# A change to a kernel

A Trainium2 kernel in raw Bass. Each change is traced through the code before it is run; then its result is given, and at the end why.

## The inputs

From the reference program:

~~~python
kernel_name = 'mk_perceiver_d2_seqx_r2_3ed189'
~~~

The reference program's inputs, by name, type and shape:

~~~text
x: float32 [8, 64, 512]
ctx_768: float32 [8, 1601, 384]
mask_BxS2_bk0: bool [8, 1601]
mask_BxS_bf1: bool [8, 64]
mask_BxS2_bf1: bool [8, 1601]
L0_xattn_ln_x_g: float32 [384]
L0_xattn_ln_x_b: float32 [384]
L0_xattn_ln_l_g: float32 [512]
L0_xattn_ln_l_b: float32 [512]
L0_xattn_qn_g: float32 [64]
L0_xattn_kn_g: float32 [64]
L0_xattn_Wq: float32 [512, 512]
L0_xattn_Wkv: float32 [1024, 384]
L0_xattn_Wlkv: float32 [1024, 512]
L0_xattn_Wo: float32 [512, 512]
L0_xattn_bo: float32 [512]
L0_attn_qkv_w: float32 [512, 1536]
L0_attn_qkv_b: float32 [1536]
L0_attn_out_w: float32 [512, 512]
L0_attn_out_b: float32 [512]
L0_ffn_Wg_s: float32 [1024, 512]
L0_ffn_Wu_s: float32 [1024, 512]
L0_ffn_Wd_s: float32 [512, 1024]
L0_ffn_Wg: float32 [8, 1024, 512]
L0_ffn_Wu: float32 [8, 1024, 512]
L0_ffn_Wd: float32 [8, 512, 1024]
L0_ffn_Wr: float32 [8, 512]
L0_ffn_rb: float32 [8]
L1_xattn_Wq: float32 [512, 128]
L1_xattn_Wk: float32 [384, 128]
L1_xattn_Wv: float32 [384, 512]
L1_xattn_W_film_in: float32 [512, 1024]
L1_xattn_b_film_in: float32 [1024]
L1_xattn_W_film_out: float32 [512, 1024]
L1_xattn_b_film_out: float32 [1024]
L1_xattn_g_norm_in: float32 [512]
L1_xattn_b_norm_in: float32 [512]
L1_xattn_g_norm_out: float32 [512]
L1_xattn_b_norm_out: float32 [512]
L1_xattn_g_ffn: float32 [512]
L1_xattn_b_ffn: float32 [512]
L1_xattn_W1: float32 [512, 2048]
L1_xattn_b1: float32 [2048]
L1_xattn_W2: float32 [2048, 512]
L1_xattn_b2: float32 [512]
L1_xattn_log_dt: float32 [512]
L1_xattn_A_re: float32 [512, 64]
L1_xattn_A_im: float32 [512, 64]
L1_xattn_C_re: float32 [512, 64]
L1_xattn_C_im: float32 [512, 64]
L1_xattn_D_skip: float32 [512]
L1_xattn_mod_gate: float32 []
L1_attn_wq: float32 [512, 512]
L1_attn_wk: float32 [512, 32]
L1_attn_wv: float32 [512, 32]
L1_attn_wo: float32 [512, 512]
L1_ffn_Wr: float32 [512, 8]
L1_ffn_W1: float32 [8, 512, 2048]
L1_ffn_W2: float32 [8, 2048, 512]
~~~

## The kernel

This version passes the check below. Parts that the changes do not touch are left out, as marked.

~~~python
from contextlib import ExitStack
import numpy as np
import concourse.bass as bass
from concourse import mybir
ALU = mybir.AluOpType
ACT = mybir.ActivationFunctionType
AXX = mybir.AxisListType.X
F32 = mybir.dt.float32
F32R = mybir.dt.float32r
BF16 = mybir.dt.bfloat16
U8 = mybir.dt.uint8
P = 128
NB, SEQ, D = 8, 64, 512
TOK = NB * SEQ
NT = TOK // P
KD = D // P
CTX, DC = 1601, 384
# ... lines 18 to 23 left out
MASKED = -1e30
FIRST = 1
class Steps:
    def __init__(self, eng, sem, base=0):
        self.eng, self.sem, self.n, self.base = eng, sem, 0, base
    def did(self, ins):
        ins.then_inc(self.sem, 1)
        self.n += 1
    def wait(self):
        self.eng.wait_ge(self.sem, self.base + self.n)
# ... lines 34 to 49 left out
class Stage:
# ... lines 51 to 60 left out
    def sb(self, name, shape, dt=F32):
        return self.ctx.enter_context(self.nc.sbuf_tensor(f"{self.name}_{name}", shape, dt))
    def ps(self, name, shape, dt=F32):
        return self.ctx.enter_context(self.nc.psum_tensor(f"{self.name}_{name}", shape, dt))
    def sem(self, name):
        self.sems.append(self.nc.alloc_semaphore(f"{self.name}_{name}"))
        return self.sems[-1]
# ... lines 68 to 76 left out
class Norm:
# ... lines 78 to 84 left out
        self.own, self.inverted = s.sem(f"{name}_own"), s.sem(f"{name}_inverted")
    def on_vector(self, dve, src, dst, turn=0):
# ... lines 87 to 93 left out
        dve.reciprocal(self.rstd[:], self.rstd[:]).then_inc(self.inverted, 1)
        dve.wait_ge(self.inverted, turn + 1)
        for t in range(n):
            dve.tensor_scalar(dst[:, t, :], src[:, t, :], self.mv[:, t, 0:1], self.rstd[:, t:t + 1],
                              ALU.subtract, ALU.mult).then_inc(self.normed, 1)
# ... lines 99 to 108 left out
def transpose_tokens(pe, turned_psum, src, ident, ready, filled, drained=None, n=NT):
    pe.wait_ge(*ready)
# ... lines 111 to 116 left out
def xattn0(g):
# ... lines 118 to 134 left out
    with Stage(nc, "a") as s:
# ... lines 136 to 170 left out
        top = s.sb("top", [P, 2, 2])
        shared_top = s.sb("shared_top", [P, 2, 2])
        total = s.sb("total", [P, 2, 2])
# ... lines 174 to 203 left out
        means_full, centred = s.sem("means_full"), s.sem("centred")
# ... lines 205 to 210 left out
        scores_full, scores_out = s.sem("scores_full"), s.sem("scores_out")
# ... lines 212 to 250 left out
        def _(sp):
# ... lines 252 to 282 left out
            sp.wait_ge(centred, KC)
# ... lines 284 to 297 left out
            sp.wait_ge(scores_full, NB * PAIRS)
# ... lines 299 to 311 left out
        def _(pool):
# ... lines 313 to 327 left out
            for b in range(NB):
# ... lines 329 to 332 left out
                pool.tensor_scalar(mask[:], mask8[:, b % 2, :], MASKED, -MASKED, ALU.mult, ALU.add).then_inc(mask_ready, 1)
                pool.wait_ge(mask_ready, b + 1)
                if b >= 1:
                    pool.wait_ge(scores_full, PAIRS * b)
# ... lines 337 to 341 left out
            pool.tensor_tensor(g.x[:], g.x[:], bo[:].unsqueeze(1).to_broadcast([P, NT, D]), ALU.add).then_inc(x_biased, 1)
        @block.vector
        def _(dve):
# ... lines 345 to 386 left out
            def take_scores(b, p):
# ... lines 388 to 390 left out
                dve.wait_ge(scores_full, n + 1)
                for h in range(2):
                    if n >= 2:
                        dve.wait_ge(turned_probs, 4 * (n - 2) + 3 + h)
                    dve.tensor_tensor_reduce(out=probs[:, n % 2 * 2 + h, :].rearrange("p (c n) -> p c n", c=2),
                                             in0=sc[h][:, :, 0:BANK], in1=mask[:].rearrange("p (c n) -> p c n", c=2),
                                             scale=1.0, scalar=3e38, op0=ALU.add, op1=ALU.min,
                                             accum_out=top[:, n % 2, h:h + 1]).then_inc(scores_out, 1)
# ... lines 399 to 430 left out
            def put_latent_v(t):
                dve.wait_ge(latent_v_full, t + 1)
                dve.wait_ge(v_bias_out, 1)
                dve.tensor_tensor(latent_v[:, t, :], head_bank(t), v_bias[:], ALU.subtract).then_inc(latent_v_out, 1)
# ... lines 435 to 448 left out
            for k in range(KC):
                dve.tensor_tensor(wk_centred[:, k, :], wk[:, k, :], sc[0][:, 1, :], ALU.subtract).then_inc(centred, 1)
# ... lines 451 to 490 left out
        def _(act):
# ... lines 492 to 501 left out
            def square(b, t):
# ... lines 503 to 511 left out
            def put_keys(b, t):
                n, m = CT * b + t, size(t)
                act.wait_ge(turned_keys, n + 1)
                act.activation(k_T[:, :, t * P:t * P + m], turned[t % 2][:, :, 0:m], ACT.Copy).then_inc(keys_out, 1)
# ... lines 516 to 520 left out
            def put_second(b, p, q):
# ... lines 522 to 525 left out
                act.activation(probs_place(2 * p + 1, q), probs_bank(1, q), ACT.Copy).then_inc(second_out, 1)
# ... lines 527 to 533 left out
            def put_back(n):
# ... lines 535 to 546 left out
                act.activation(mixed_T[:, n % 2, :, :], turned_mix, ACT.Copy).then_inc(back_out, 1)
# ... lines 548 to 559 left out
            def put_queries(n):
# ... lines 561 to 565 left out
                else:
                    act.activation(dst[:, :, t * P:(t + 1) * P], turned_bank(n), ACT.Copy).then_inc(q_out, 1)
            def put_v_bias():
                act.wait_ge(v_bias_full, 1)
                act.activation(v_bias[:], head_bank(0), ACT.Copy).then_inc(v_bias_out, 1)
                act.wait_ge(v_bias_full, 2)
                act.activation(v_bias_T[:], head_bank(1)[:, 0:4], ACT.Copy).then_inc(v_bias_out, 1)
# ... lines 573 to 651 left out
        def _(pe):
# ... lines 653 to 660 left out
            def project(b, t):
# ... lines 662 to 670 left out
                cols = slice(t % 2 * P, (t % 2 + 1) * P)
# ... lines 672 to 686 left out
            def scores(b, p):
# ... lines 688 to 696 left out
                for c in range(2):
                    for h in range(2):
                        r = slice(h * SEQ, (h + 1) * SEQ)
# ... lines 700 to 704 left out
                last.then_inc(scores_full, 1)
            def swap_tops(n):
                pe.wait_ge(scores_out, 2 * n + 2)
                side_free()
                pe.matmul(side[:, DC:DC + 2], swap[:], top[:, n % 2, :], start=True, stop=True).then_inc(swapped, 1)
                wrote["swaps"] += 1
            def add_totals(n):
                pe.wait_ge(exped, 2 * n + 2)
                side_free()
                pe.matmul(side[:, DC + 2:DC + 4], both[:], total[:, n % 2, :], start=True, stop=True
# ... lines 715 to 750 left out
            for k in range(KC):
                last = pe.matmul(sc[0][:, 0, :], bias[:, k:k + 1].to_broadcast([P, P]), wk[:, k, :], start=(k == 0),
# ... lines 753 to 759 left out
            pe.wait_ge(centred, KC)
# ... lines 761 to 789 left out
            def bias_of_values():
                pe.wait_ge(wv_early_in, 16)
                pe.wait_ge(heads_made, 2 * NT - 1)
                for k in range(KC):
                    last = pe.matmul(head_bank(0), bias[:, k:k + 1].to_broadcast([P, P]), wv_early[:, k, :],
# ... lines 795 to 812 left out
            def output_heads(p):
# ... lines 814 to 821 left out
                for k in range(KC):
                    for h in range(2):
                        at = (2 * p + h) * SEQ
                        pe.matmul(out[h], wv[:, k, at:at + SEQ], mixed_place(k, 2 * p + h), start=(k == 0), stop=False,
                                  skip_group_check=True)
                for odd in range(2):
                    r = slice(odd * SEQ, (odd + 1) * SEQ)
                    for b in range(odd, NB, 2):
                        for h in range(2):
                            at = slice((2 * p + h) * SEQ, (2 * p + h + 1) * SEQ)
                            last = pe.matmul(out[h][:, b * SEQ:(b + 1) * SEQ], latent_v[r, b // 2, at],
                                             latent_probs[r, b // 2, at], start=False, stop=(b == NB - 1),
                                             skip_group_check=True)
# ... lines 835 to 850 left out
            for b in range(NB):
# ... lines 852 to 891 left out
                scores(b, 0)
                some(4)
                swap_tops(n)
                for p in range(PAIRS):
                    if p + 1 < PAIRS:
                        scores(b, p + 1)
# ... lines 898 to 919 left out
                if p + 1 < PAIRS:
                    for t in range(3):
                        mix_tile(n + 1, t)
                turn_mix(n)
                if p + 1 < PAIRS:
                    for t in range(3, 7):
                        mix_tile(n + 1, t)
                output_heads(p)
                if p + 1 < PAIRS:
                    for t in range(7, CT):
                        mix_tile(n + 1, t)
                output_tokens(p)
def causal_attention(g, name, w_dram, n_k, rope, v_dram, v_cols, wo_dram, bias_dram, scale):
    nc, d = g.nc, g.dram
    H, HD = 16, 32
    NQK = 4 + n_k
    NPROJ = NQK * (2 if rope else 1)
    with Stage(nc, name) as s:
        w = s.sb("w", [P, KD, NPROJ * P])
# ... lines 939 to 952 stand in the diff
            half = s.sb("half", [P, TOK])
            cos = s.sb("cos", [P, TOK])
            sin = s.sb("sin", [P, TOK])
        else:
# ... lines 957 to 970 stand in the diff
        block = s.block()
        R_PROJ = NT
        R_V = R_PROJ + NPROJ
        R_TILE = R_V + NT
        R_Y = R_TILE + 4 * NT
        W_HALVES = 2
        SIDE_IN = 16 * (2 if rope else 3)
        @block.sync
        def _(sp):
            sp.dma_start(w[:, 0:KD // 2, :], d[w_dram][:, 0:KD // 2, :]).then_inc(qk_in, 16)
            if rope:
                sp.dma_start(cos[:], d["rope_cos"]).then_inc(side_in, 16)
                sp.dma_start(sin[:], d["rope_sin"]).then_inc(side_in, 16)
            else:
                sp.dma_start(bias[:], d[bias_dram + "_qk"]).then_inc(side_in, 16)
                sp.dma_start(bias_v[:], rows(d[bias_dram + "_v"])).then_inc(side_in, 16)
                sp.dma_start(bias_o[:], rows(d[bias_dram + "_o"])).then_inc(side_in, 16)
            sp.dma_start(wo[:], d[wo_dram]).then_inc(o_in, 16)
            sp.wait_ge(v_ready, 1)
            sp.dma_start(v_swapped[0:SEQ, :, :], v[SEQ:P, :, :]).then_inc(v_moved, 16)
# ... lines 991 to 1005 stand in the diff
                                   ALU.add).then_inc(biased, 1)
        @block.vector
        def _(dve):
            own = Steps(dve, dve_own)
            norm.on_vector(dve, g.x, g.hn)
            dve.wait_ge(side_in, SIDE_IN)
            if rope:
                for n in range(NQK):
                    u = R_PROJ + 2 * n
                    dve.wait_ge(ring_full, u + 1)
                    own.did(dve.tensor_tensor(qk_T[:, n, :], flat(ring[u % 4]), cos[:], ALU.mult))
                    own.wait()
                    dve.sem_inc(ring_out, 1)
                    dve.wait_ge(ring_full, u + 2)
                    own.did(dve.tensor_tensor(half[:], flat(ring[(u + 1) % 4]), sin[:], ALU.mult))
                    own.wait()
                    dve.sem_inc(ring_out, 1)
                    dve.tensor_tensor(qk_T[:, n, :], qk_T[:, n, :], half[:], ALU.add).then_inc(heads_ready, 1)
                    dve.wait_ge(heads_ready, n + 1)
            else:
                for n in range(NQK):
                    u = R_PROJ + n
                    dve.wait_ge(ring_full, u + 1)
# ... lines 1029 to 1035 stand in the diff
                if rope:
                    own.did(dve.tensor_copy(v[:, t, :], part))
                else:
# ... lines 1039 to 1073 stand in the diff
                dve.wait_ge(ring_full, R_Y + t + 1)
                dve.tensor_tensor(g.x[:, t, :], flat(ring[(R_Y + t) % 4]), g.x[:, t, :], ALU.add).then_inc(x_out, 1)
        @block.scalar
        def _(act):
            act.dma_start(w[:, KD // 2:KD, :], d[w_dram][:, KD // 2:KD, :]).then_inc(qk_in, 16)
            act.dma_start(wv[:], d[v_dram]).then_inc(v_in, 16)
            norm.on_scalar(act, g.eps[:])
            for t in range(NT):
                act.wait_ge(ring_full, t + 1)
# ... lines 1083 to 1090 stand in the diff
                    exponentiate(t + 1)
                if t >= 2:
                    act.wait_ge(ring_full, R_TILE + 4 * (t - 2) + 4)
                for j in range(2):
                    u = R_TILE + 4 * t + j
                    act.wait_ge(ring_full, u + 1)
                    act.activation(probs_T[:, t % 2, 4 * j:4 * j + 4, :], ring[u % 4][:],
                                   ACT.Copy).then_inc(ring_out, 1)
                u = R_TILE + 4 * t + 2
                act.wait_ge(ring_full, u + 2)
                for cp in range(2):
                    act.activation(o_T[:, cp::2, t * P:(t + 1) * P], ring[(u + cp) % 4][:, 0:2, :],
                                   ACT.Copy).then_inc(ring_out, 1)
        @block.tensor
        def _(pe):
            pe.wait_ge(norm.normed, NT)
            for t in range(NT):
                for k in range(KD):
                    last = pe.transpose(ring[t][:, k, :], g.hn[:, t, k * P:(k + 1) * P], g.ident[:])
                last.then_inc(ring_full, 1)
            pe.wait_ge(qk_in, 16 * W_HALVES)
            for n in range(NPROJ):
                u = R_PROJ + n
                pe.wait_ge(ring_out, max(u - 3, NT))
                col = (n // 2 + n % 2 * NQK) if rope else n
                for k in range(KD):
# ... lines 1117 to 1123 stand in the diff
                for k in range(KD):
# ... lines 1125 to 1136 stand in the diff
                        for b in range(2):
                            rows_b = slice(b * SEQ, b * SEQ + SEQ)
# ... lines 1139 to 1156 stand in the diff
                pe.wait_ge(ring_out, u)
                if t == 0:
                    pe.wait_ge(v_moved, 32)
                for half_c in range(2):
                    for i in range(4):
                        for b in range(2):
                            for cp in range(2):
                                h = (2 * half_c + cp) * 4 + i
                                at = slice(cp * SEQ, cp * SEQ + SEQ)
                                tok = slice(b * SEQ, b * SEQ + SEQ)
                                cols = slice(h * HD, (h + 1) * HD) if v_cols > HD else slice(0, HD)
                                values = v if cp == b else v_swapped
                                last = pe.matmul(ring[(u + cp) % 4][i * HD:(i + 1) * HD, half_c, tok],
                                                 values[at, t, cols], probs_T[at, t % 2, 2 * i + half_c, tok],
                                                 start=True, stop=True)
                last.then_inc(ring_full, 2)
            pe.wait_ge(ring_out, R_Y)
            for t in range(NT):
                pe.wait_ge(o_in, 16)
# ... lines 1176 to 1179 left out
                last.then_inc(ring_full, 1)
def flat(bank):
    return bank[:].rearrange("p k n -> p (k n)")
E_N = 8
TOP = 2
def choose(dve, own, probs, above, equal, before, rank, chosen):
    mine = probs[:].unsqueeze(3).to_broadcast([P, NT, E_N, E_N])
    other = probs[:].unsqueeze(2).to_broadcast([P, NT, E_N, E_N])
    own.did(dve.tensor_tensor(above[:], other, mine, ALU.is_gt))
    own.did(dve.tensor_tensor(equal[:], other, mine, ALU.is_equal))
    own.wait()
    flat_equal = equal[:].rearrange("p t e f -> p t (e f)")
    own.did(dve.tensor_tensor(flat_equal, flat_equal, before[:].unsqueeze(1).to_broadcast([P, NT, E_N * E_N]),
# ... lines 1193 to 1196 left out
    own.did(dve.tensor_reduce(rank[:], above[:], AXX, ALU.add))
# ... lines 1198 to 1202 left out
def shared_and_routed_experts(g):
# ... lines 1204 to 1223 left out
    for u, (t, c) in enumerate(order):
        for part in range(2):
            key = (owner(t), c, part)
            if key not in wide_of:
                wide_of[key] = len(wide_first)
# ... lines 1229 to 1231 left out
            wide_last[wide_of[key]] = u
        key = (owner(t), c)
        if key not in down_of:
            down_of[key] = len(down_first)
# ... lines 1236 to 1238 left out
        down_last[down_of[key]] = u
# ... lines 1240 to 1243 left out
    for u in range(UNITS + 2):
        if 1 <= u <= UNITS:
            uses.append(("hidden", u - 1))
# ... lines 1247 to 1250 left out
    with Stage(nc, "c") as s:
# ... lines 1252 to 1255 left out
        before = s.sb("before", [P, E_N * E_N])
# ... lines 1257 to 1279 left out
        hidden = s.sb("hidden", [P, 2, D])
# ... lines 1281 to 1283 left out
        picked = ss.tmp[:].rearrange("p a b -> p (a b)").rearrange("p (n d) -> p n d", d=D)
        gate_up = [s.ps(f"gate_up{i}", [P, D]) for i in range(4)]
        turn = [s.ps(f"turn{i}", [P, KD, P]) for i in range(2)]
        y = [s.ps(f"y{i}", [P, D]) for i in range(2)]
# ... lines 1288 to 1290 left out
        ones_made, zeroed, cleared = s.sem("ones_made"), s.sem("zeroed"), s.sem("cleared")
# ... lines 1292 to 1313 left out
        def _(sp):
# ... lines 1315 to 1318 left out
            sp.wait_ge(zeroed, 1)
            sp.dma_start(g.dispatch_dram.rearrange("(n p) d -> p n d", p=P),
                         y_rows[:, 0, :].unsqueeze(1).to_broadcast([P, ROUTED, D])).then_inc(cleared, 16)
# ... lines 1322 to 1360 left out
        def _(pool):
            pool.memset(y_rows[:, 0, :], 0.0).then_inc(zeroed, 1)
            pool.memset(ones[:], 1.0).then_inc(ones_made, 1)
            pool.wait_ge(ones_made, 1)
            pool.affine_select(out=lower[:], in_=ones[:], compare_op=ALU.is_ge, fill=0.0, base=-1, pattern=[[1, P]],
                               channel_multiplier=-1).then_inc(ones_made, 1)
# ... lines 1367 to 1376 left out
            for t in range(NT):
                for k in range(TOP):
                    pool.indirect_dma_start(out=picked[:, t * TOP + k, :], out_offset=None, in_=g.y_dram[:, :],
# ... lines 1380 to 1382 left out
        def _(dve):
            own = Steps(dve, dve_own)
            norm.on_vector(dve, g.x, g.hn)
            def choose_experts():
                dve.wait_ge(probs_ready, 1)
                choose(dve, own, probs, above, equal, before, chosen, weight[:])
                dve.sem_inc(chosen_ready, 1)
            def make_slots():
                dve.wait_ge(counted, 1)
                total = y[1][:, NT * E_N:2 * NT * E_N].rearrange("p (t e) -> p t e", t=NT)
# ... lines 1393 to 1395 left out
                for t in range(NT):
                    own.did(dve.tensor_tensor(count[:, t + 1, :], count[:, t, :], total[:, t, :], ALU.add))
# ... lines 1398 to 1406 left out
                dve.sem_inc(count_out, 1)
                pairs = above[:, 0, :, :]
                own.did(dve.tensor_tensor(pairs, before[:].rearrange("p (e f) -> p e f", e=E_N),
                                          over[:].unsqueeze(1).to_broadcast([P, E_N, E_N]), ALU.mult))
                own.wait()
                own.did(dve.tensor_reduce(over_before[:], pairs, AXX, ALU.add))
# ... lines 1413 to 1418 left out
                own.did(dve.scalar_tensor_tensor(out=moved, in0=place[:], scalar=P - 0.5,
                                                 in1=step[:].unsqueeze(1).to_broadcast([P, NT, E_N]), op0=ALU.is_gt,
                                                 op1=ALU.mult))
                own.did(dve.tensor_tensor(place[:], place[:], table[:, E_N:2 * E_N].unsqueeze(1)
                                          .to_broadcast([P, NT, E_N]), ALU.add))
# ... lines 1424 to 1428 left out
                own.did(dve.tensor_reduce(slot_f[:, 0, :], place[:], AXX, ALU.max))
                own.did(dve.tensor_reduce(slot_f[:, 1, :], place[:], AXX, ALU.add))
                own.wait()
                own.did(dve.tensor_tensor(slot_f[:, 1, :], slot_f[:, 1, :], slot_f[:, 0, :], ALU.subtract))
# ... lines 1433 to 1435 left out
                own.did(dve.tensor_tensor(later, over_end[0:1, :].unsqueeze(1).to_broadcast([1, OVER, E_N]),
                                          table[0:1, 2 * E_N:].rearrange("p (j e) -> p j e", j=OVER), ALU.is_le))
                own.wait()
                own.did(dve.tensor_reduce(expert_f[:], later, AXX, ALU.add))
# ... lines 1440 to 1442 left out
                dve.sem_inc(experts_ready, 1)
            def make_shares():
                for k in range(TOP):
                    mine = equal[:, :, k, :]
# ... lines 1447 to 1457 left out
            dve.tensor_tensor(probs[:], y[0][:, 0:NT * E_N].rearrange("p (t e) -> p t e", t=NT),
                              bias[:].unsqueeze(1).to_broadcast([P, NT, E_N]), ALU.add).then_inc(biased, 1)
            choose_experts()
            for u in range(UNITS + 2):
                if u < UNITS:
                    dve.wait_ge(silu_ready, u + 1)
                    dve.wait_ge(wide_done, u + 1)
                    if u >= 2:
                        dve.wait_ge(turn_full, use_of["hidden", u - 2] + 1)
# ... lines 1467 to 1487 left out
        def _(act):
            norm.on_scalar(act, g.eps[:])
            for t in range(NT):
                act.wait_ge(head_full, t + 1)
                act.activation(g.hT[:, :, t * P:(t + 1) * P],
                               gate_up[t][:].rearrange("p (k n) -> p k n", k=KD), ACT.Copy).then_inc(head_out, 1)
            def rows_turned(t):
# ... lines 1495 to 1498 left out
                act.activation(h_rows[:, t % 3], turn[n % 2][:], ACT.Copy).then_inc(rows_out, 1)
# ... lines 1500 to 1502 left out
            for u in range(UNITS + 2):
# ... lines 1504 to 1508 left out
                if 1 <= u <= UNITS:
# ... lines 1510 to 1513 left out
                    act.activation(hidden_T[:, (u - 1) % 2], turn[n % 2][:], ACT.Copy).then_inc(hidden_out, 1)
# ... lines 1515 to 1519 left out
                for t in range(FRONT, TILES - BACK):
                    if last_unit[t] + 2 == u:
# ... lines 1522 to 1525 left out
                        act.activation(y_rows[:, j % 2, :], y[t % 2][:], ACT.Copy).then_inc(y_copied, 1)
# ... lines 1527 to 1613 left out
def capacity_experts(g):
    nc, d = g.nc, g.dram
    F = 2048
    FC = F // P
    CAP = -(-TOK * TOP * 5 // (4 * E_N))
# ... lines 1619 to 1626 left out
    with Stage(nc, "f") as s:
# ... lines 1628 to 1630 left out
        before = s.sb("before", [P, E_N * E_N])
# ... lines 1632 to 1652 left out
        hidden = s.sb("hidden", [P, FC, CAP])
# ... lines 1654 to 1669 left out
        turned_full, turned_out, routed, centred = (s.sem("turned_full"), s.sem("turned_out"), s.sem("routed"),
                                                    s.sem("centred"))
# ... lines 1672 to 1677 left out
        ring_full, ring_out = s.sem("ring_full"), s.sem("ring_out")
# ... lines 1679 to 1685 left out
        def _(sp):
            def load_w1(n):
                if n >= CHUNKS:
                    e, c = divmod(n - CHUNKS, 2)
                    sp.wait_ge(ring_full, e * N_RING + W1_READ[c])
                sp.dma_start(w1[:, n % CHUNKS], d["L1_ffn_W1"][n // 2, n % 2]).then_inc(w1_in[n % CHUNKS], 16)
            def load_w2(n):
                if n >= CHUNKS:
                    e, c = divmod(n - CHUNKS, 2)
                    sp.wait_ge(ring_full, e * N_RING + W2_READ[c])
# ... lines 1696 to 1716 left out
        def _(pool):
# ... lines 1718 to 1721 left out
            pool.affine_select(out=earlier[:], in_=earlier[:], compare_op=ALU.is_gt, fill=0.0, base=0,
                               pattern=[[P, NT], [-1, TOK]], channel_multiplier=1).then_inc(pool_own, 1)
# ... lines 1724 to 1745 left out
        def _(dve):
# ... lines 1747 to 1754 left out
            dve.tensor_tensor(probs[:], logits, stat[:].unsqueeze(2).to_broadcast([P, NT, E_N]),
                              ALU.subtract).then_inc(centred, 1)
# ... lines 1757 to 1764 left out
            dve.sem_inc(gates_ready, 1)
            def place_tokens(e):
# ... lines 1767 to 1770 left out
                for t in range(NT):
                    mine = gate[:, t, e:e + 1]
# ... lines 1773 to 1784 left out
            def take_tokens(e):
# ... lines 1786 to 1794 left out
                dve.sem_inc(tokens_ready, 1)
# ... lines 1796 to 1801 left out
            def find_slots():
                mine = place[:].rearrange("p e t -> p t e")
# ... lines 1804 to 1835 left out
        def _(act):
            act.dma_start(numbers[:], d["token_numbers"]).then_inc(r_in, 16)
            norm.on_scalar(act, g.eps[:])
            for t in range(NT):
                act.wait_ge(turned_full, t + 1)
                act.activation(g.hT[:, :, t * P:(t + 1) * P], acc[t][:].rearrange("p (k n) -> p k n", k=KD),
                               ACT.Copy).then_inc(turned_out, 1)
            act.wait_ge(centred, 1)
            act.activation(probs[:], probs[:], ACT.Exp).then_inc(exped, 1)
            act.wait_ge(r_in, 80)
            act.activation(gate[:, :, E_N], numbers[:], ACT.Copy).then_inc(numbered, 1)
            act.wait_ge(pool_own, 1)
            act.dma_start(g.y_dram[0:1, :], zero[:]).then_inc(zero_stored, 16)
            for e in range(E_N):
                act.wait_ge(rows_full, e + 1)
                act.activation(gate_rows[:, e, :], acc[e % NT][:], ACT.Copy).then_inc(rows_out, 1)
            def put_hidden(e, n):
                lo, hi = TRIPLES[n]
                use = e * N_RING + n
                act.wait_ge(ring_full, use + 1)
                act.activation(hidden[:, lo:hi, :], ring[use % 3][:, 0:(hi - lo) * CAP]
                               .rearrange("p (m n) -> p m n", m=hi - lo), ACT.Relu).then_inc(ring_out, 1)
            def put_y_T(e, j):
                lo, hi = DOWN[j]
                use = e * N_RING + len(TRIPLES) + j
                act.wait_ge(ring_full, use + 1)
                if e >= 1:
                    act.wait_ge(y_full, 2 * e)
                act.activation(y_T[:, lo:hi, :], ring[use % 3][:, 0:(hi - lo) * CAP]
                               .rearrange("p (m n) -> p m n", m=hi - lo), ACT.Copy).then_inc(ring_out, 1)
# ... lines 1866 to 1889 left out
        def _(pe):
# ... lines 1891 to 1931 left out
            def wide(e, n):
# ... lines 1933 to 1936 left out
                if use >= 3:
                    pe.wait_ge(ring_out, use - 2)
# ... lines 1939 to 1947 left out
                last.then_inc(ring_full, 1)
            def down(e, j):
                lo, hi = DOWN[j]
                use = e * N_RING + len(TRIPLES) + j
                pe.wait_ge(ring_out, max(use - 2, e * N_RING + len(TRIPLES)))
# ... lines 1953 to 1961 left out
                last.then_inc(ring_full, 1)
            def turn_y(e):
                pe.wait_ge(ring_out, (e + 1) * N_RING)
# ... lines 1965 to 1992 left out
class StateSpace:
# ... lines 1994 to 2005 left out
        self.loaded, self.own = s.sem("ss_loaded"), s.sem("ss_own")
# ... lines 2007 to 2015 left out
    def steps_on_scalar(self, act):
        act.wait_ge(self.loaded, 96)
        act.activation(self.dt[:], self.dt[:], ACT.Exp).then_inc(self.dt_ready, 1)
    def waves_on_scalar(self, act):
        v = self.v
        act.wait_ge(self.phased, 1)
        act.activation(v["er"][:], v["ar"][:], ACT.Exp).then_inc(self.waved, 1)
        act.activation(v["rs"][:], v["rs"][:], ACT.Sin).then_inc(self.waved, 1)
        act.activation(v["rc"][:], v["rc"][:], ACT.Sin).then_inc(self.waved, 1)
    def on_vector(self, dve):
        dve.wait_ge(self.inverse_in, 1)
        dve.reciprocal(self.v["t2"][:], self.v["t2"][:]).then_inc(self.inverse_out, 1)
    def on_gpsimd(self, pool):
        v, inp, own = self.v, self.inp, Steps(pool, self.own)
# ... lines 2030 to 2052 left out
        pool.sem_inc(self.phased, 1)
# ... lines 2054 to 2056 left out
        pool.sem_inc(self.inverse_in, 1)
# ... lines 2058 to 2087 left out
        def square(c, wr, wi):
# ... lines 2089 to 2123 left out
def xattn1_context(g, c_T):
    nc, d = g.nc, g.dram
    HD, HEADS, ROUNDS = 32, 4, 4
# ... lines 2127 to 2130 left out
    KEEP = 3
    def size(t):
        return P if t < CFULL else CLAST
    with Stage(nc, "d2") as s:
# ... lines 2135 to 2146 left out
        scores = s.sb("scores", [P, KEEP, 2, CTX])
# ... lines 2148 to 2151 left out
        total = s.sb("total", [P, 2, 2])
# ... lines 2153 to 2167 left out
        scores_full, scores_out = s.sem("scores_full"), s.sem("scores_out")
        picked, exped, probs_ready = s.sem("picked"), s.sem("exped"), s.sem("probs_ready")
# ... lines 2170 to 2217 left out
        def _(pool):
# ... lines 2219 to 2224 left out
            def prepare(b):
                par = b % 2
                pool.wait_ge(mask_in[par], 32 * (b // 2 + 1))
                if b >= 2:
                    pool.wait_ge(scores_full, NC * (b - 1))
# ... lines 2230 to 2233 left out
            for b in range(NB):
                for r in range(2):
                    pool.wait_ge(exped, 2 * b + r + 1)
                    sc = scores[:, b % KEEP, r, :]
                    pool.tensor_tensor(sc, sc, left[:, r, :], ALU.subtract).then_inc(probs_ready, 1)
# ... lines 2239 to 2241 left out
        def _(dve):
            own = Steps(dve, dve_own)
            norm.on_vector(dve, g.x, g.hn)
            def pick(b, r, aside=lambda: None):
# ... lines 2246 to 2249 left out
                for n in range(ROUNDS):
# ... lines 2251 to 2260 left out
                    else:
                        ins.then_inc(picked, 1)
                    if n == 0:
                        aside()
            def invert(b):
                dve.wait_ge(exped, 2 * b + 2)
                dve.reciprocal(total[:, b % 2, :], total[:, b % 2, :]).then_inc(inverted, 1)
# ... lines 2268 to 2272 left out
        def _(act):
            own = Steps(act, act_own)
            def put_keys(b):
                for c, (lo, hi) in enumerate(CHUNKS):
                    act.wait_ge(keys_full, NC * b + c + 1)
                    if b >= 2 and c == 0:
                        act.wait_ge(scores_full, NC * (b - 1))
                    act.activation(k_T[:, b % 2, lo:hi], bank_of_keys(b, c)[:, 0:hi - lo], ACT.Copy).then_inc(keys_out, 1)
            def put_scores(b):
                if b >= KEEP:
                    act.wait_ge(mean_full, 2 * (b - KEEP) + 2)
                for c, (lo, hi) in enumerate(CHUNKS):
                    act.wait_ge(scores_full, NC * b + c + 1)
                    for r in range(2):
                        act.activation(scores[:, b % KEEP, r, lo:hi], bank_of_scores(b, c, r)[:, 0:hi - lo],
                                       ACT.Copy).then_inc(scores_out, 1)
            def exponentials(b, r):
                act.wait_ge(picked, 2 * b + r + 1)
                if b >= 2:
                    act.wait_ge(share_ready, 2 * (b - 1))
                top = neg_top[:, b % 2, r:r + 1]
# ... lines 2294 to 2301 left out
                act.sem_inc(exped, 1)
# ... lines 2303 to 2309 left out
            def put_mean(b):
# ... lines 2311 to 2313 left out
                act.activation(mean_T[:, 0:8, :], mean[0][:], ACT.Copy).then_inc(mean_out, 1)
                act.wait_ge(mean_full, 2 * b + 2)
                act.activation(mean_T[:, 8:CFULL, :], mean[1][:, 0:CFULL - 8, :], ACT.Copy).then_inc(mean_out, 1)
                act.activation(mean_T[0:CLAST, CFULL, :], mean[1][0:CLAST, CFULL - 8, :], ACT.Copy).then_inc(mean_out, 1)
            def put_mix(b):
# ... lines 2319 to 2321 left out
                act.activation(mixed[:], mix[:], ACT.Copy).then_inc(mix_out, 1)
                act.wait_ge(turned_full, b + 1)
                act.activation(c_T[:, :, b * SEQ:(b + 1) * SEQ], turned[:], ACT.Copy).then_inc(turned_out, 1)
            norm.on_scalar(act, g.eps[:])
            put_keys(0)
            for t in range(NT):
                act.wait_ge(h_full, t + 1)
                act.activation(g.hT[:, :, t * P:(t + 1) * P], mean[t % 2][:].rearrange("p (k u) n -> p k (u n)", k=KD),
                               ACT.Copy).then_inc(h_out, 1)
            act.wait_ge(pool_own, 2)
            act.wait_ge(q_full, 1)
            for h in range(HEADS):
                r = slice(h * HD, (h + 1) * HD)
                act.activation(q_diag[r, :, h % 2 * SEQ:(h % 2 + 1) * SEQ],
                               ks[0][r, :].rearrange("p (b q) -> p b q", b=NB), ACT.Copy).then_inc(q_out, 1)
# ... lines 2337 to 2351 left out
        def _(pe):
# ... lines 2353 to 2361 left out
            def score(b):
                pe.wait_ge(mask_ready, b + 1)
                for c, (lo, hi) in enumerate(CHUNKS):
# ... lines 2365 to 2375 left out
                    last.then_inc(scores_full, 1)
# ... lines 2377 to 2435 left out
def film_and_mlp(g, c_T):
    nc, d = g.nc, g.dram
    F = 2048
    FC = F // P
    with Stage(nc, "d3") as s:
# ... lines 2441 to 2457 left out
        hidden = s.sb("hidden", [P, FC, TOK])
# ... lines 2459 to 2467 left out
        masked, gates_ready = s.sem("masked"), s.sem("gates_ready")
        ring_full, ring_out = s.sem("ring_full"), s.sem("ring_out")
# ... lines 2470 to 2479 left out
        def _(sp):
# ... lines 2481 to 2490 left out
            for q in range(4):
                if q in (1, 3):
                    sp.wait_ge(ring_full, R_IN + 2 * KD if q == 1 else R_WIDE)
                sp.dma_start(w_down[q], d["L1_xattn_W2"][:, q * KD:(q + 1) * KD, :]).then_inc(down_in[q], 16)
        @block.vector
        def _(dve):
            own = Steps(dve, own_dve)
            dve.wait_ge(v_in, V_IN)
            for k in range(KC):
                dve.tensor_tensor(c_T[:, k, :], c_T[:, k, :], mask8[:], ALU.mult).then_inc(masked, 1)
# ... lines 2501 to 2689 left out
def constants(g):
    nc = g.nc
    with Stage(nc, "i") as s:
# ... lines 2693 to 2695 left out
        def _(pool):
# ... lines 2697 to 2702 left out
            pool.affine_select(out=g.ident[:], in_=g.ident[:], compare_op=ALU.not_equal, fill=1.0, base=0,
                               pattern=[[-1, P]], channel_multiplier=1).then_inc(made, 1)
# ... lines 2705 to 2817 left out
~~~

## The check

Each version is built for the chip and then run in the instruction-level simulator with its race detector on. The run must end, and the outputs must be finite and agree with the reference within bounds. A version can fail by a data race, a semaphore race, a deadlock, NaN or inf, wrong values, a read of memory that it has not written, or a refusal by the build. The simulator fills memory that was never written with NaN and refuses most reads of bytes that still belong to an earlier tile.

## Change 1, to the kernel above

~~~diff
--- before.py
+++ after.py
@@ -939,14 +939,16 @@
         wv = s.sb("wv", [P, KD, v_cols])
         wo = s.sb("wo", [P, KD, D])
         norm = Norm(s)
-        square = s.sb("square", [P, P])
-        causal = s.sb("causal", [P, SEQ])
+        picked = s.sb("picked", [P, 4, 2, SEQ])
+        hidden = s.sb("hidden", [P, 4, 2, SEQ])
+        pick_row = s.sb("pick_row", [P, 2, SEQ], BF16)
+        mask_row = s.sb("mask_row", [P, 2, SEQ], BF16)
         qk_T = s.sb("qk_T", [P, NQK, TOK])
         v = s.sb("v", [P, NT, v_cols])
         v_swapped = s.sb("v_swapped", [P, NT, v_cols])
-        scores = s.sb("scores", [P, 2, H, SEQ])
-        top = s.sb("top", [P, 2, H])
-        total = s.sb("total", [P, 2, H])
+        scores = s.sb("scores", [P, NT, H, SEQ])
+        top = s.sb("top", [P, NT, H])
+        total = s.sb("total", [P, NT, H])
         probs_T = s.sb("probs_T", [P, 2, 8, P])
         o_T = s.sb("o_T", [P, 4, TOK])
         if rope:
@@ -957,14 +959,14 @@
             bias = s.sb("bias", [P, NQK])
             bias_v = s.sb("bias_v", [P, v_cols])
             bias_o = s.sb("bias_o", [P, D])
-        bank = [s.ps(f"bank{i}", [P, 2, 4, SEQ]) for i in range(4)]
+        bank = s.ps("bank", [P, 4, 2, 4, SEQ])
         ring = [s.ps(f"ring{i}", [P, 4, P]) for i in range(4)]
         qk_in, v_in, o_in, side_in = s.sem("qk_in"), s.sem("v_in"), s.sem("o_in"), s.sem("side_in")
-        mask_made = s.sem("mask_made")
+        zeroed, mask_made, rows_made = s.sem("zeroed"), s.sem("mask_made"), s.sem("rows_made")
         ring_full, ring_out = s.sem("ring_full"), s.sem("ring_out")
         heads_ready = s.sem("heads_ready")
         v_ready, v_moved = s.sem("v_ready"), s.sem("v_moved")
-        scores_full, masked, centred = s.sem("scores_full"), s.sem("masked"), s.sem("centred")
+        scores_full, centred = s.sem("scores_full"), s.sem("centred")
         exped, probs_ready, probs_turned = s.sem("exped"), s.sem("probs_ready"), s.sem("probs_turned")
         o_full, o_out, biased, x_out = s.sem("o_full"), s.sem("o_out"), s.sem("biased"), s.sem("x_out")
         dve_own = s.sem("dve_own")
@@ -991,15 +993,15 @@
             sp.dma_start(v_swapped[SEQ:P, :, :], v[0:SEQ, :, :]).then_inc(v_moved, 16)
         @block.gpsimd
         def _(pool):
-            pool.memset(square[:], 0.0).then_inc(mask_made, 1)
-            pool.wait_ge(mask_made, 1)
-            pool.affine_select(out=square[:], in_=square[:], compare_op=ALU.is_ge, fill=MASKED, base=0,
-                               pattern=[[-1, P]], channel_multiplier=1).then_inc(mask_made, 1)
-            pool.wait_ge(mask_made, 2)
-            pool.tensor_copy(causal[0:SEQ, :], square[0:SEQ, 0:SEQ]).then_inc(mask_made, 1)
-            pool.tensor_copy(causal[SEQ:P, :], square[SEQ:P, SEQ:P]).then_inc(mask_made, 1)
+            pool.memset(picked[:], 0.0).then_inc(zeroed, 1)
+            pool.memset(hidden[:], 0.0).then_inc(zeroed, 1)
+            pool.wait_ge(zeroed, 2)
+            pool.affine_select(out=picked[:], in_=picked[:], compare_op=ALU.not_equal, fill=1.0, base=0,
+                               pattern=[[-HD, 4], [HD, 2], [-1, SEQ]], channel_multiplier=1).then_inc(mask_made, 1)
+            pool.affine_select(out=hidden[:], in_=hidden[:], compare_op=ALU.is_ge, fill=MASKED, base=0,
+                               pattern=[[-HD, 4], [HD, 2], [-1, SEQ]], channel_multiplier=1).then_inc(mask_made, 1)
             if not rope:
-                pool.wait_ge(mask_made, 4)
+                pool.wait_ge(mask_made, 2)
                 pool.wait_ge(norm.normed, NT)
                 pool.wait_ge(side_in, SIDE_IN)
                 pool.tensor_tensor(g.x[:], g.x[:], bias_o[:].unsqueeze(1).to_broadcast([P, NT, D]),
@@ -1029,7 +1031,7 @@
                     own.did(dve.tensor_scalar(qk_T[:, n, :], flat(ring[u % 4]), bias[:, n:n + 1], None, ALU.add))
                     own.wait()
                     dve.sem_inc(ring_out, 1)
-            for t in range(NT):
+            def put_values(t):
                 u = R_V + t
                 dve.wait_ge(ring_full, u + 1)
                 part = flat(ring[u % 4])[:, 0:v_cols]
@@ -1039,35 +1041,46 @@
                     own.did(dve.tensor_tensor(v[:, t, :], part, bias_v[:], ALU.add))
                 own.wait()
                 dve.sem_inc(ring_out, 1)
-            dve.sem_inc(v_ready, 1)
-            dve.wait_ge(mask_made, 4)
+                if t == NT - 1:
+                    dve.sem_inc(v_ready, 1)
             def centre(t):
-                if t >= 2:
-                    dve.wait_ge(ring_full, R_TILE + 4 * (t - 2) + 2)
                 dve.wait_ge(scores_full, t // 2 + 1)
-                for i in range(4):
-                    dve.tensor_tensor(scores[:, t % 2, 4 * i:4 * i + 4, :], bank[i][:, t % 2, :, :],
-                                      causal[:].unsqueeze(1).to_broadcast([P, 4, SEQ]), ALU.add).then_inc(masked, 1)
-                dve.wait_ge(masked, 4 * t + 4)
-                own.did(dve.tensor_reduce(top[:, t % 2, :], scores[:, t % 2, :, :], AXX, ALU.max))
-                own.wait()
-                dve.tensor_tensor(scores[:, t % 2, :, :], scores[:, t % 2, :, :],
-                                  top[:, t % 2, :].unsqueeze(2).to_broadcast([P, H, SEQ]),
-                                  ALU.subtract).then_inc(centred, 1)
+                mine = bank[:, :, t % 2, :, :]
+                own.did(dve.tensor_reduce(top[:, t, :].rearrange("p (i c) -> p i c", i=4), mine, AXX, ALU.max))
+                own.wait()
+                dve.tensor_tensor(scores[:, t, :, :].rearrange("p (i c) k -> p i c k", i=4), mine,
+                                  top[:, t, :].rearrange("p (i c) -> p i c", i=4).unsqueeze(3)
+                                  .to_broadcast([P, 4, 4, SEQ]), ALU.subtract).then_inc(centred, 1)
             def divide(t):
                 dve.wait_ge(exped, t + 1)
-                own.did(dve.tensor_reduce(total[:, t % 2, :], scores[:, t % 2, :, :], AXX, ALU.add))
-                own.wait()
-                own.did(dve.reciprocal(total[:, t % 2, :], total[:, t % 2, :]))
-                own.wait()
-                dve.tensor_tensor(scores[:, t % 2, :, :], scores[:, t % 2, :, :],
-                                  total[:, t % 2, :].unsqueeze(2).to_broadcast([P, H, SEQ]),
+                own.did(dve.tensor_reduce(total[:, t, :], scores[:, t, :, :], AXX, ALU.add))
+                own.wait()
+                own.did(dve.reciprocal(total[:, t, :], total[:, t, :]))
+                own.wait()
+                dve.tensor_tensor(scores[:, t, :, :], scores[:, t, :, :],
+                                  total[:, t, :].unsqueeze(2).to_broadcast([P, H, SEQ]),
                                   ALU.mult).then_inc(probs_ready, 1)
-            centre(0)
-            for t in range(NT):
-                if t + 1 < NT:
-                    centre(t + 1)
-                divide(t)
+            if rope:
+                for t in range(NT):
+                    put_values(t)
+                centre(0)
+                for t in range(NT):
+                    if t + 1 < NT:
+                        centre(t + 1)
+                    divide(t)
+            else:
+                centre(0)
+                centre(1)
+                divide(0)
+                put_values(0)
+                divide(1)
+                put_values(1)
+                centre(2)
+                put_values(2)
+                centre(3)
+                put_values(3)
+                divide(2)
+                divide(3)
             if not rope:
                 dve.wait_ge(biased, 1)
             for t in range(NT):
@@ -1083,8 +1096,13 @@
                 act.activation(g.hT[:, :, t * P:(t + 1) * P], ring[t % 4][:], ACT.Copy).then_inc(ring_out, 1)
             def exponentiate(t):
                 act.wait_ge(centred, t + 1)
-                act.activation(scores[:, t % 2, :, :], scores[:, t % 2, :, :], ACT.Exp,
+                act.activation(scores[:, t, :, :], scores[:, t, :, :], ACT.Exp,
                                scale=scale).then_inc(exped, 1)
+            act.wait_ge(mask_made, 2)
+            for i in range(4):
+                r = slice(HD * i, HD * i + HD)
+                act.activation(pick_row[r], picked[r, i], ACT.Copy).then_inc(rows_made, 1)
+                act.activation(mask_row[r], hidden[r, i], ACT.Copy).then_inc(rows_made, 1)
             exponentiate(0)
             for t in range(NT):
                 if t + 1 < NT:
@@ -1117,7 +1135,7 @@
                     last = pe.matmul(flat(ring[u % 4]), w[:, k, col * P:(col + 1) * P], g.hT[:, k, :],
                                      start=(k == 0), stop=(k == KD - 1))
                 last.then_inc(ring_full, 1)
-            for t in range(NT):
+            def values(t):
                 u = R_V + t
                 pe.wait_ge(ring_out, u - 3)
                 pe.wait_ge(v_in, 16)
@@ -1125,12 +1143,16 @@
                     last = pe.matmul(flat(ring[u % 4])[:, 0:v_cols], g.hT[:, k, t * P:(t + 1) * P], wv[:, k, :],
                                      start=(k == 0), stop=(k == KD - 1))
                 last.then_inc(ring_full, 1)
-            pe.wait_ge(ring_out, R_TILE)
-            if rope:
-                pe.wait_ge(heads_ready, NQK)
             def pair_scores(pair):
                 if pair >= 1:
-                    pe.wait_ge(masked, 8 * pair)
+                    pe.wait_ge(centred, 2 * pair)
+                for h in range(2):
+                    for b in range(2):
+                        for i in range(4):
+                            r = slice(HD * i, HD * i + HD)
+                            pe.matmul(bank[b * SEQ:b * SEQ + SEQ, i].rearrange("p t c k -> p (t c) k"),
+                                      pick_row[r, h, :], mask_row[r, h, :].unsqueeze(1).to_broadcast([HD, 8, SEQ]),
+                                      start=(h == 0), stop=False, skip_group_check=True)
                 for t in (2 * pair, 2 * pair + 1):
                     for c in range(4):
                         key = 4 + (c if n_k == 4 else 0)
@@ -1139,18 +1161,37 @@
                             tok = slice(t * P + b * SEQ, t * P + b * SEQ + SEQ)
                             for i in range(4):
                                 r = slice(HD * i, HD * i + HD)
-                                last = pe.matmul(bank[i][rows_b, t % 2, c, :], qk_T[r, c, tok], qk_T[r, key, tok],
-                                                 start=True, stop=True)
+                                last = pe.matmul(bank[rows_b, i, t % 2, c, :], qk_T[r, c, tok], qk_T[r, key, tok],
+                                                 start=False, stop=True, skip_group_check=True)
                 last.then_inc(scores_full, 1)
-            pair_scores(0)
-            pair_scores(1)
+            def ready():
+                if rope:
+                    pe.wait_ge(heads_ready, NQK)
+                else:
+                    pe.wait_ge(ring_out, R_V)
+                pe.wait_ge(rows_made, 8)
+            if rope:
+                for t in range(NT):
+                    values(t)
+                ready()
+                pair_scores(0)
+                pair_scores(1)
+            else:
+                ready()
+                pair_scores(0)
+                values(0)
+                values(1)
+                pair_scores(1)
+                values(2)
+                values(3)
+            pe.wait_ge(ring_out, R_TILE)
             for t in range(NT):
                 pe.wait_ge(probs_ready, t + 1)
                 for j in range(2):
                     u = R_TILE + 4 * t + j
                     pe.wait_ge(ring_out, u - 3)
                     for m in range(4):
-                        pair = scores[:, t % 2, 8 * j + 2 * m:8 * j + 2 * m + 2, :]
+                        pair = scores[:, t, 8 * j + 2 * m:8 * j + 2 * m + 2, :]
                         last = pe.transpose(ring[u % 4][:, m, :], pair.rearrange("p h k -> p (h k)"), g.ident[:])
                     last.then_inc(ring_full, 1)
                 u = R_TILE + 4 * t + 2
~~~

### Trace

1. Hunks in order.
- Allocations: `square` and `causal` go. `picked` and `hidden` [P,4,2,64] fp32 and `pick_row` and `mask_row` [P,2,64] bf16 arrive. `scores`, `top` and `total` grow from 2 to NT=4 slots.
- PSUM: four `bank{i}` tensors become one `bank` [P,4,2,4,64].
- Semaphores: `zeroed` and `rows_made` are new, `masked` is gone.
- Pool: two memsets, then two `affine_select`.
- DVE: `put_values(t)`, a new `centre`, `divide` on slot t, and a separate order for non-rope.
- ACT: eight copies into the row tensors.
- PE: `values(t)`, mask matmuls in `pair_scores`, `ready()`, a new order, and transposes from slot t.

2. Space. Each `bank[:, i]` is 2*4*64*4 = 2048 bytes, so index i is exactly one PSUM bank. Four of those plus four `ring` banks make 8. In SBUF the growth is 8192 for `scores`, 4096+512 for the new tensors and 256 for `top` and `total`, less 768, so about 12 KiB. The visible tensors for non-rope (w 16K, wv 8K, wo 8K, qk_T 16K, v and v_swapped 16K, scores 16K, probs_T 8K, o_T 8K, biases 4K) come to about 100 KiB. The persistent tensors are not printed, so no total can be formed.

3. Is the mask right? `picked` uses p - 32i + 32h - k. For p = 32i+j, row group i holds 1 where k = j+32h. `hidden` keeps 0 where j+32h-k >= 0 and otherwise takes -1e30. The product for h=0 sends row j to query q=j (0..31) and zeros to queries 32..63. For h=1 it covers q=32..63. The sum at (q,k) is -1e30 exactly where k>q. For example q=33 comes from j=1, h=1 and is masked for k>=34. The selector 1.0 is exact in bf16, and the rounding of -1e30 is harmless. Zero times -1e30 is a zero, so the unmasked scores are untouched.

4. Who writes the rows before PE reads them? Pool: memsets increment `zeroed`, `wait_ge(zeroed, 2)`, then both selects raise `mask_made` to 2. ACT: `act.wait_ge(mask_made, 2)`, then for i=0..3 it copies `picked[r, i]` [32,2,64] into `pick_row[r]`, and the same for the mask, 8 increments in all. All 128 partitions are covered. PE: `pe.wait_ge(rows_made, 8)` inside `ready()`, which both branches call before `pair_scores(0)`.

5. Do the accumulation bits hold? The order is h, b, i. At h=0, b=0, i=0, start clears bank 0 × quadrants 0-1 and writes all 512 columns. At b=1 it clears quadrants 2-3 only, which leaves the b=0 bits alone. The h=1 matmuls have start=False, so they add. Score matmuls with start=False then meet set bits on every column and add. The Trainium skill's PSUM page says clearing is per bank × written quadrants and that a write without it adds where the bit is set; this order fits. For pair 1 the h=0 start overwrites the old contents.

6. Could row tiles collide in a bank? Row tile i writes only `bank[:, i]`, in both the mask and the score matmuls. The two b halves are column tiles on disjoint quadrants, which may share the bank. Operands: bf16 with bf16 for the mask, fp32 with fp32 for scores. The moving shape [32,8,64] equals the output [64 partitions, 8, 64], N=512, one bank. No rule is broken here.

7. Are the DVE operands legal? `mine` is [P,4,4,64] with steps 512, 64, 1, i.e. three free dims across four banks. The advanced page permits one instruction to read several banks. The subtraction has one PSUM input and one SBUF input, with `top` broadcast along k, and writes SBUF. `choose` already shows a tensor_tensor and a reduce over three free dims. Head order 4i+c equals the old slice `4 * i:4 * i + 4`.

8. Can PE overwrite a bank that DVE reads? `pe.wait_ge(centred, 2 * pair)` is 2 for pair 1. `centred` reaches 2 after both subtractions for t=0 and t=1, and each preceding reduce was drained by `own.wait()`. Reads of t=2 wait for scores_full 2, attached to the last in-order matmul. So PE writing and DVE reading are disjoint in time.

9. Removed waits. `ring_full R_TILE + 4*(t-2)+2` guarded reuse of slot t%2 of `scores`. With slot t in `scores`, `top` and `total` no slot is reused, and the transposes now read `scores[:, t, ...]`. `probs_T` still has two slots, and its ACT wait on `R_TILE + 4*(t-2)+4` is retained. The DVE `mask_made` wait went with `causal`.

10. Non-rope schedule: R_V=12, R_TILE=16, R_Y=32. PE: ring_out 12 (4 by ACT, 8 by DVE after own waits), so `qk_T` is complete. It runs pair 0, then values(0) u=12 needs 9 and values(1) u=13 needs 10, both met. DVE: centre(0), centre(1) give centred 2, so PE runs pair 1. ACT does exponentiate(0) and (1), then stops on ring_full 17. DVE: divide(0) exped 1, put_values(0) ring_full 13, divide(1) exped 2, put_values(1) ring_full 14, centre(2) scores_full 2, put_values(2) ring_full 15, centre(3), put_values(3) ring_full 16, ring_out 16, v_ready. divide(2) then needs exped 3.

11. Does divide(2) close a cycle? PE passes R_TILE, has probs_ready 1, and fills 17 and 18. ACT drains them and PE passes ring_out 18. `v_moved` 32 follows v_ready, which came before divide(2). ring_full becomes 20, ACT drains, and its t=1 trip issues exponentiate(2): centred 3 is met. divide(2) runs. At ACT t=2 exponentiate(3) frees divide(3); PE at t=2 needs only probs_ready 3. The last trip uses 28..31, ring_out 32. No cycle appears.

12. Rope order: PE issues all values, then heads_ready and rows, then pairs 0 and 1. DVE puts all values, then centre(0), centre(1), divide(0), centre(2). Pair 1 depends only on centred 2. All ends normally.

13. Semaphore mixing: `ring_out` is raised by DVE up to R_TILE, and ACT adds more only after ring_full 17, which PE gives after waiting R_TILE. No wait can be met by the wrong engine. `v_ready` is raised at t=3 after an own wait, with t=0..2 already waited.

14. Ring reuse: values(2), u=14, goes to ring 2 and needs ring_out 11, meaning use 10 was drained. values(3) needs 12. Transpose u=16 reuses ring 0 after 16. Nothing overlaps.

15. Weighing: no fault is found. The riskiest new access is the merged accumulation into `bank` with DVE reading it across four banks; `pe.wait_ge(centred, 2 * pair)` and `start=(h == 0)` close it. The residual doubt is builder acceptance of the wide select pattern, and the unprinted space. The forecast is a pass.

Verdict before the run: it passes the check (chance of passing: 85 in 100).

### Result

The version passed the check. It also gave the right result on a Trainium2 chip.

## Why change 1 passed

A near version failed with a semaphore race:

~~~text
SemaphoreRace: Activation (I-7932) increments semaphore 113:b_ring_out from 15 to 16 and is not ordered after PE (I-8219)'s wait for it >= 14, which can be met by DVE (I-7874) (incremented it to 14) and also by this update: on hardware the wait may pass after either.
~~~

From that version to this one (the hunks that bear on the fault; 6 others are left out):

~~~diff
--- before.py
+++ after.py
@@ -1185,4 +1185,5 @@
                 values(2)
                 values(3)
+            pe.wait_ge(ring_out, R_TILE)
             for t in range(NT):
                 pe.wait_ge(probs_ready, t + 1)
~~~

The near version broke on `ring_out`, which ACT and DVE both raise. In the non-rope order PE can reach its transposes while DVE still has values to drain: `divide(0)` raises `probs_ready` to 1 before `put_values(0)` runs. The near version lacked the `pe.wait_ge(ring_out, R_TILE)` that now stands before the transpose loop.

With R_TILE = 16, the second transpose group has u = 17 and waits for `ring_out` >= 14. The message reports this wait: DVE (I-7874) brought the count to 14, and Activation (I-7932) raised it from 15 to 16 without being ordered after PE's wait (I-8219). The pairing of I-8219 with u = 17 and of I-7932 with ACT's copy of use 16 is likely; the message names no source line.

Had `put_values(0)` made the count 13, ACT's increment could make it 14 while use 13 in ring 1 was still undrained. PE would then overwrite values that DVE had not read (not run).

Now PE waits for 16 first. All four value drains are then counted, and ACT's next increment needs `ring_full` 17, which PE gives only after that wait. The rule that a wait met by one engine's increment must not also be satisfiable by another engine's increment that is ordered neither after that wait nor after the increments the wait counted comes in part from the message; the other counts come from the code.

The trace in hindsight. Step 13 decided it, with step 10's order behind it: ACT adds only after `ring_full` 17, and PE gives that after waiting R_TILE. Step 15 then ranked the accumulation into `bank` as the riskiest access, although the near run failed on `ring_out`.

Step 13 is false in "`ring_out` is raised by DVE up to R_TILE": ACT raises the first 4 and DVE the next 12, as step 10 has for its first 12. Step 11 is false in "PE at t=2 needs only probs_ready 3": its transposes also wait for `ring_out` 21 and 22, and its value matmuls for 26. Neither alters the result.

The pass settles step 15's doubts about the wide select pattern and about space. Step 2 could form no total because the persistent tensors are left out.

To carry over. When work is reordered so that one engine can start its later uses of a shared ring before another has drained its earlier ones, check each wait on the shared count for increments from both engines, and find the wait that separates the two phases.
